# Audio tower layer: token convolution, attention, layer norms, top-2 expert mixture

A Trainium2 kernel in raw Bass, and a series of changes to it. Each change is traced through the code, then its result is given.

The kernel handles 32 sequences as 16 groups of two, in a software pipeline whose iterations run from t = -2 to 17. In each iteration the five engine queues work on groups d = t + 2, c = t + 1, n = t, m = t - 1 and f = t - 2: convolution, first norm with queries, keys and values, attention with gating, experts, and the final fold. The tensor engine writes eight PSUM banks that the scalar and vector engines read; gpsimd does elementwise SBUF work and the sync queue moves data. All order between engines comes from counting semaphores, most of which rise by a fixed number per group. Several float32 operands are split into high and low parts so that products in the float32r matmul format keep their accuracy.

## The inputs

The reference program's inputs, by name, type and shape:

~~~text
x: float32 [32, 256, 128]
L0_tok_filt: float32 [8, 128]
L0_tok_W_k: float32 [1024, 64]
L0_tok_b_k: float32 [64]
L0_attn_Wq: float32 [64, 64]
L0_attn_bq: float32 [64]
L0_attn_Wk: float32 [64, 64]
L0_attn_bk: float32 [64]
L0_attn_Wv: float32 [64, 64]
L0_attn_bv: float32 [64]
L0_attn_Wo: float32 [64, 64]
L0_attn_bo: float32 [64]
L0_ffn_Wg: float32 [64, 8]
L0_ffn_bg: float32 [8]
L0_ffn_bias: float32 [8]
L0_ffn_W1: float32 [8, 64, 128]
L0_ffn_b1: float32 [8, 128]
L0_ffn_W2: float32 [8, 128, 64]
L0_ffn_b2: float32 [8, 64]
~~~

## The kernel

This version passes the check below.

~~~python
from contextlib import ExitStack
import numpy as np
import concourse.bass as bass
from concourse import mybir
F32 = mybir.dt.float32
F32R = mybir.dt.float32r
U32 = mybir.dt.uint32
ALU = mybir.AluOpType
ACT = mybir.ActivationFunctionType
AX = mybir.AxisListType
SEQS, LEN, DIN = 32, 256, 128
TAPS, D = 8, 64
WIN = LEN - TAPS
HALF = WIN // 2
PAIR = 2
GROUPS = SEQS // PAIR
TOK = PAIR * WIN
EXPERTS, HID = 8, 128
EPAIRS = EXPERTS // 2
CHUNKS = 2 * PAIR
VCOLS = PAIR * D + 4
EPS = 1e-5
EXP_LN_SET = 6
KSCALE = D ** -0.5
HTAPS = TAPS // 2
SPAN = WIN + HTAPS
C_BTOK, C_BQ, C_BK, C_BO, C_B1, C_B2, C_FILT, C_BV = 0, 1, 2, 3, 4, 12, 16, 24
NCOLS = 25
R_BG, R_BIAS, R_QK0, R_IOTA = 0, 32, 64, 68
NROWS = 100
K_ID, K_CENTER, K_MEAN, K_FOLD = 0, 128, 256, 384
NCONST = K_FOLD + D
def audio_tower(nc, xt, wtok, cols, const, wqk, wv, wot, rows, bdg, w1, w2, out, weights_dram):
    ctx = ExitStack()
    with ctx:
        def sb(name, shape, dt=F32):
            return ctx.enter_context(nc.sbuf_tensor(name, shape, dt))
        def bank(name):
            return ctx.enter_context(nc.psum_tensor(name, [128, 512], F32))
        def sem(name):
            return ctx.enter_context(nc.semaphore(name))
        wtok_sb = sb("wtok_sb", [128, TAPS, D])
        wconv = sb("wconv", [128, HTAPS, 2, D])
        wconv_hi = sb("wconv_hi", [128, HTAPS, 2 * D], F32R)
        wconv_lo = sb("wconv_lo", [128, HTAPS, 2 * D], F32R)
        col = sb("col", [128, NCOLS])
        row = sb("row", [128, NROWS])
        cst = sb("cst", [128, NCONST])
        bqk = sb("bqk", [128, 1])
        eps = sb("eps", [128, 1])
        warm = sb("warm", [128, 128])
        wqk_sb = sb("wqk_sb", [128, 2 * D])
        wqk_s = sb("wqk_s", [128, 2 * D])
        wqk_hi = sb("wqk_hi", [128, 2 * D], F32R)
        wqk_lo = sb("wqk_lo", [128, 2 * D], F32R)
        wv_sb = sb("wv_sb", [D, D])
        wot_sb = sb("wot_sb", [D, D])
        bv_wide = sb("bv_wide", [D, 128])
        wval = sb("wval", [128, VCOLS])
        bval = sb("bval", [128, VCOLS])
        wg_sb = sb("wg_sb", [128, 2 * EXPERTS])
        w1_sb = sb("w1_sb", [128, EXPERTS, HID])
        w1_hi = sb("w1_hi", [128, EXPERTS, HID], F32R)
        w1_lo = sb("w1_lo", [128, EXPERTS, HID], F32R)
        w2_sb = sb("w2_sb", [HID, EXPERTS, D])
        ident = cst[:, K_ID:K_ID + 128]
        center = cst[:, K_CENTER:K_CENTER + 128]
        meanof = cst[:, K_MEAN:K_MEAN + 128]
        fold = cst[:, K_FOLD:K_FOLD + D]
        x_sb = [sb(f"x{i}", [128, PAIR, LEN]) for i in range(2)]
        x_hi = sb("x_hi", [128, PAIR, LEN], F32R)
        x_lo = sb("x_lo", [128, PAIR, LEN], F32R)
        late = sb("late", [D, PAIR, WIN])
        hsum = sb("hsum", [128, WIN])
        h = [sb(f"h{i}", [128, WIN]) for i in range(2)]
        h2 = [sb(f"h2_{i}", [128, WIN]) for i in range(2)]
        sq = [sb(f"sq{i}", [128, WIN]) for i in range(2)]
        lnv = [sb(f"lnv{i}", [128, WIN]) for i in range(2)]
        rstd = [sb(f"rstd{i}", [128, WIN]) for i in range(2)]
        xn = sb("xn", [128, WIN])
        xn2 = sb("xn2", [128, WIN])
        ts = sb("ts", [128, TOK], F32R)
        xs = [sb(f"xs{i}", [128, TOK], F32R) for i in range(2)]
        qs = sb("qs", [128, TOK], F32R)
        kk = sb("kk", [128, 2, TOK], F32R)
        v_sb = sb("v_sb", [128, 2, VCOLS])
        kmask = sb("kmask", [128, 2, PAIR])
        mask = sb("mask", [128, 2, PAIR])
        nmax = sb("nmax", [128, PAIR, 2])
        psum_p = sb("psum_p", [128, PAIR, 2])
        rsum = sb("rsum", [128, PAIR, 2])
        rmask = sb("rmask", [128, PAIR, 2])
        p_sb = [sb(f"p{b}", [128, 2, WIN]) for b in range(PAIR)]
        pt_sb = [sb(f"pt{b}", [128, 2, WIN]) for b in range(PAIR)]
        lg = sb("lg", [128, CHUNKS, EXPERTS])
        top = sb("top", [128, CHUNKS, 8])
        topi = sb("topi", [128, CHUNKS, 8], U32)
        gbias = sb("gbias", [128, CHUNKS * EXPERTS])
        topf = sb("topf", [128, CHUNKS, 2])
        dlt = sb("dlt", [128, CHUNKS])
        eg = sb("eg", [128, CHUNKS])
        den = sb("den", [128, CHUNKS])
        gw1 = sb("gw1", [128, CHUNKS])
        gw2 = sb("gw2", [128, CHUNKS])
        oh1 = sb("oh1", [128, CHUNKS, EXPERTS])
        oh2 = sb("oh2", [128, CHUNKS, EXPERTS])
        cw1 = sb("cw1", [128, CHUNKS, EXPERTS])
        cw2 = sb("cw2", [128, CHUNKS, EXPERTS])
        cw = sb("cw", [128, EXPERTS, CHUNKS])
        ct_sb = sb("ct_sb", [CHUNKS * EXPERTS, HALF])
        cb = sb("cb", [128, EPAIRS, TOK])
        hid = [sb(f"hid{i}", [128, TOK]) for i in range(4)]
        acc = [sb(f"acc{i}", [128, TOK]) for i in range(2)]
        total = sb("total", [128, TOK])
        bank_h = [bank("bank_h0"), bank("bank_h1")]
        bank_y = [bank("bank_y0"), bank("bank_y1")]
        bank_s = [bank("bank_s0"), bank("bank_s1")]
        bank_a = bank("bank_a")
        bank_b = bank("bank_b")
        par_conv = sem("par_conv")
        par_const = sem("par_const")
        par_attn = sem("par_attn")
        par_moe = sem("par_moe")
        warm_ready = sem("warm_ready")
        set_pool = sem("set_pool")
        set_conv = sem("set_conv")
        set_dve = sem("set_dve")
        set_pe = sem("set_pe")
        passed = sem("passed")
        x_in = [sem("x_in0"), sem("x_in1")]
        o_out = [sem("o_out0"), sem("o_out1")]
        xh_ready = sem("xh_ready")
        xl_ready = sem("xl_ready")
        conv_done = sem("conv_done")
        late_ready = sem("late_ready")
        hsum_ready = sem("hsum_ready")
        h_ready = sem("h_ready")
        cen = [sem("cen1"), sem("cen2")]
        sqr = [sem("sqr1"), sem("sqr2")]
        var = [sem("var1"), sem("var2")]
        lnd = [sem("lnd1"), sem("lnd2")]
        rsd = [sem("rsd1"), sem("rsd2")]
        xn_ready = sem("xn_ready")
        xn2_ready = sem("xn2_ready")
        thi = sem("thi")
        tlo = sem("tlo")
        xhi = sem("xhi")
        xlo = sem("xlo")
        qk_done = sem("qk_done")
        qkh_ready = sem("qkh_ready")
        qkl_ready = sem("qkl_ready")
        k_copied = sem("k_copied")
        v_done = sem("v_done")
        v_ready = sem("v_ready")
        kmask_ready = sem("kmask_ready")
        mask_ready = sem("mask_ready")
        sc_done = sem("sc_done")
        nmax_ready = sem("nmax_ready")
        ex_ready = sem("ex_ready")
        rs_ready = sem("rs_ready")
        rm_ready = sem("rm_ready")
        p_ready = sem("p_ready")
        pt_done = sem("pt_done")
        pt_ready = sem("pt_ready")
        pv_done = sem("pv_done")
        h2_ready = sem("h2_ready")
        gate_done = sem("gate_done")
        topk = sem("topk")
        dlt_ready = sem("dlt_ready")
        eg_ready = sem("eg_ready")
        ct_done = sem("ct_done")
        ct_ready = sem("ct_ready")
        cb_in = [sem("cb_in0"), sem("cb_in1")]
        ct_stored = sem("ct_stored")
        l1_done = sem("l1_done")
        hid_ready = [sem("hid_even"), sem("hid_odd")]
        y_done = sem("y_done")
        acc_ready = sem("acc_ready")
        sum_ready = sem("sum_ready")
        fin_done = sem("fin_done")
        out_ready = sem("out_ready")
        WARMUP = 12
        N_CONV, N_ATTN, N_MOE = 2, 5, 4
        TOPK = 10
        def after(eng, s, value):
            if not isinstance(value, int) or value > 0:
                eng.wait_ge(s, value)
        def hold(eng, s, value):
            eng.wait_ge(s, value)
            eng.sem_inc(passed, 1)
        def after_hold(eng, s, value):
            if not isinstance(value, int) or value > 0:
                hold(eng, s, value)
        def run(iteration):
            for t in range(-2, GROUPS + 2):
                iteration(t, t % 2, t + 2 < GROUPS, -1 <= t < GROUPS - 1, 0 <= t < GROUPS, 1 <= t <= GROUPS, t >= 2)
        def low_parts(eng, dst, src):
            eng.tensor_tensor(dst[D:128, 0:WIN], src[0:D, :], dst[0:D, 0:WIN].bitcast(F32), ALU.subtract)
            return eng.tensor_tensor(dst[0:D, WIN:TOK], src[D:128, :], dst[D:128, WIN:TOK].bitcast(F32),
                                     ALU.subtract)
        def add(eng, m, p):
            eng.wait_ge(acc_ready, 4 * m + p + 1)
            if p == 1:
                after(eng, fin_done, m)
                eng.tensor_tensor(total[:, :], acc[0][:, :], acc[1][:, :], ALU.add).then_inc(sum_ready, 1)
            else:
                eng.wait_ge(sum_ready, 3 * m + p - 1)
                eng.tensor_tensor(total[:, :], total[:, :], acc[p % 2][:, :], ALU.add).then_inc(sum_ready, 1)
        block = ctx.enter_context(nc.Block())
        @block.sync
        def _(sp):
            sp.dma_start(wtok_sb[:, :, :], wtok).then_inc(par_conv, 16)
            sp.dma_start(cst[:, :], const).then_inc(par_const, 16)
            for dst, src in ((wqk_sb[0:D, :], wqk), (wqk_sb[D:128, :], wqk), (wv_sb[:, :], wv), (wot_sb[:, :], wot),
                             (row[:, :], rows)):
                sp.dma_start(dst, src).then_inc(par_attn, 16)
            for dst, src in ((w1_sb[0:D, :, :], w1), (w1_sb[D:128, :, :], w1), (w2_sb[:, :, :], w2),
                             (wg_sb[:, :], bdg)):
                sp.dma_start(dst, src).then_inc(par_moe, 16)
            def store_weights(m):
                hold(sp, ct_ready, m + 1)
                for half in range(2):
                    after_hold(sp, cb_in[half], 32 * m)
                sp.dma_start(weights_dram.rearrange("e (j t) -> (e j) t", j=CHUNKS),
                             ct_sb[:, :]).then_inc(ct_stored, 16)
            def spread(m, half):
                if half == 0:
                    hold(sp, ct_stored, 16 * m + 16)
                    after_hold(sp, acc_ready, 4 * m)
                for s in range(2):
                    src = weights_dram.rearrange("(p s) t -> s p t", s=2)[s:s + 1, 2 * half:2 * half + 2, :]
                    sp.dma_start(cb[s * D:s * D + D, 2 * half:2 * half + 2, :],
                                 src.to_broadcast([D, 2, TOK])).then_inc(cb_in[half], 16)
            def iteration(t, odd, d_, c_, n_, m_, f_):
                d, c, m, f = t + 2, t + 1, t - 1, t - 2
                if d_:
                    after_hold(sp, xh_ready, d - 1)
                    after_hold(sp, xl_ready, d - 1)
                    if not (isinstance(t, int) and d == 0):
                        sp.dma_start(x_sb[odd][:, :, :], xt[d]).then_inc(x_in[odd], 16)
                if m_:
                    store_weights(m)
                if f_:
                    hold(sp, out_ready, f + 1)
                    sp.dma_start(out[f], h2[odd][:, :]).then_inc(o_out[odd], 16)
                if m_:
                    spread(m, 0)
                    spread(m, 1)
                if c_:
                    hold(sp, qkl_ready, 2 * c + 2)
                    sp.dma_start(kk[0:D, :, :].bitcast(F32), kk[D:128, :, :].bitcast(F32)).then_inc(k_copied, 16)
            run(iteration)
            for i in range(2):
                sp.wait_ge(o_out[i], 16 * GROUPS // 2)
        @block.gpsimd
        def _(pool):
            pool.memset(eps[:, :], EPS).then_inc(set_pool, 1)
            def scale(n, b):
                pool.wait_ge(rm_ready, 2 * n + b + 1)
                pool.tensor_tensor(p_sb[b][0:HALF, :, :], p_sb[b][0:HALF, :, :],
                                   rmask[0:HALF, b, :].unsqueeze(2).to_broadcast([HALF, 2, WIN]),
                                   ALU.mult).then_inc(p_ready, 1)
            def iteration(t, odd, d_, c_, n_, m_, f_):
                d, n, m, f = t + 2, t, t - 1, t - 2
                if f_:
                    add(pool, f, 2)
                if n_:
                    scale(n, 0)
                    scale(n, 1)
                if d_:
                    pool.wait_ge(xh_ready, d + 1)
                    pool.tensor_tensor(x_lo[:, :, :], x_sb[odd][:, :, :], x_hi[:, :, :].bitcast(F32),
                                       ALU.subtract).then_inc(xl_ready, 1)
                if m_:
                    add(pool, m, 1)
            run(iteration)
        @block.scalar
        def _(act):
            act.add_instruction(mybir.InstLoadActFuncSet(
                name=nc.get_next_instruction_name(), engine=mybir.EngineType.Activation, ins=[], outs=[],
                act_func_set_id=EXP_LN_SET))
            act.dma_start(col[:, :], cols).then_inc(par_conv, 16)
            act.dma_start(x_sb[0][:, :, :], xt[0]).then_inc(x_in[0], 16)
            def exps(n, b):
                act.wait_ge(nmax_ready, 2 * n + b + 1)
                after(act, pt_done, 2 * n + b - 1)
                after(act, rs_ready, 2 * n + b - 1)
                for i in range(2):
                    last = act.activation(p_sb[b][0:HALF, i, :], bank_s[b][0:HALF, i * WIN:(i + 1) * WIN], ACT.Exp,
                                          bias=nmax[0:HALF, b, i:i + 1], accum_out=psum_p[0:HALF, b, i:i + 1])
                last.then_inc(ex_ready, 1)
            def relu(m, e):
                p, s = e // 2, e % 2
                act.wait_ge(l1_done, 8 * m + e + 1)
                after(act, y_done, 4 * m + p - 1)
                act.activation(hid[2 * (p % 2) + s][:, :], bank_h[s][:, 0:TOK], ACT.Relu,
                               bias=col[:, C_B1 + e:C_B1 + e + 1]).then_inc(hid_ready[s], 1)
            def square(g, which, src):
                act.wait_ge(cen[which], g + 1)
                after(act, var[which], g)
                act.activation(sq[which][:, :], src[:, 0:WIN], ACT.Square).then_inc(sqr[which], 1)
            def rsqrt(g, which, src, used):
                act.wait_ge(var[which], g + 1)
                act.activation(lnv[which][:, :], src[:, WIN:2 * WIN], ACT.Ln, bias=eps[:, :]).then_inc(lnd[which], 1)
                act.wait_ge(lnd[which], g + 1)
                after(act, used, g)
                act.activation(rstd[which][:, :], lnv[which][:, :], ACT.Exp, scale=-0.5).then_inc(rsd[which], 1)
            def high_parts(dst, src):
                act.activation(dst[0:D, 0:WIN], src[0:D, :], ACT.Copy)
                return act.activation(dst[D:128, WIN:TOK], src[D:128, :], ACT.Copy)
            def turned(n, b):
                act.wait_ge(pt_done, 2 * n + b + 1)
                after(act, pv_done, n)
                act.activation(pt_sb[b][0:HALF, :, :], bank_s[b][0:HALF, 0:TOK].rearrange("p (a b) -> p a b", a=2),
                               ACT.Copy).then_inc(pt_ready, 1)
            def later_taps(c):
                act.wait_ge(conv_done, c + 1)
                after(act, hsum_ready, c)
                act.activation(late[:, :, :],
                               bank_a[D:128, 0:PAIR * SPAN].rearrange("p (a b) -> p a b", a=PAIR)[:, :, HTAPS:SPAN],
                               ACT.Identity, bias=col[D:128, C_BTOK:C_BTOK + 1]).then_inc(late_ready, 1)
            def high_queries_keys(c):
                act.wait_ge(qk_done, c + 1)
                after(act, sc_done, 2 * c)
                act.activation(qs[0:D, :], bank_b[0:D, 0:TOK], ACT.Identity, bias=bqk[0:D, :])
                act.activation(kk[D:128, 0, :], bank_b[D:128, 0:TOK], ACT.Identity,
                               bias=bqk[D:128, :]).then_inc(qkh_ready, 1)
            act.wait_ge(par_conv, 16 * N_CONV)
            act.wait_ge(set_pool, 1)
            def iteration(t, odd, d_, c_, n_, m_, f_):
                d, c, n, m = t + 2, t + 1, t, t - 1
                if m_:
                    relu(m, 1)
                if n_:
                    exps(n, 1)
                if m_:
                    relu(m, 2)
                    relu(m, 3)
                if c_:
                    rsqrt(c, 0, bank_b, xn_ready)
                if d_:
                    act.wait_ge(x_in[odd], 8 * (d - odd) + 16)
                    after(act, conv_done, d)
                    act.activation(x_hi[:, :, :], x_sb[odd][:, :, :], ACT.Copy).then_inc(xh_ready, 1)
                if c_:
                    act.wait_ge(xn_ready, c + 1)
                    after(act, qk_done, c)
                    high_parts(ts, xn).then_inc(thi, 1)
                if n_:
                    turned(n, 0)
                    turned(n, 1)
                if m_:
                    relu(m, 4)
                if c_:
                    high_queries_keys(c)
                if n_:
                    square(n, 1, bank_s[0])
                if m_:
                    relu(m, 5)
                if n_:
                    rsqrt(n, 1, bank_s[0], xn2_ready)
                if d_:
                    later_taps(d)
                if n_:
                    act.wait_ge(xn2_ready, n + 1)
                    after(act, l1_done, 8 * (n - 1))
                    high_parts(xs[odd], xn2).then_inc(xhi, 1)
                if m_:
                    relu(m, 6)
                if d_:
                    act.wait_ge(hsum_ready, d + 1)
                    after(act, h2_ready, d - 1)
                    act.activation(h[odd][:, :], hsum[:, :], ACT.Relu).then_inc(h_ready, 1)
                if m_:
                    relu(m, 7)
                if n_:
                    act.wait_ge(dlt_ready, n + 1)
                    act.activation(eg[0:HALF, :], dlt[0:HALF, :], ACT.Exp).then_inc(eg_ready, 1)
                    relu(n, 0)
                if d_:
                    square(d, 0, bank_b)
                if c_:
                    exps(c, 0)
            run(iteration)
        @block.vector
        def _(dve):
            dve.memset(warm[:, :], 0.0).then_inc(warm_ready, 1)
            dve.wait_ge(par_conv, 16 * N_CONV)
            dve.tensor_tensor(wconv[:, :, :, :], wtok_sb[:, :, :].rearrange("p (s f) k -> p f s k", s=2),
                              col[:, C_FILT:C_FILT + TAPS].rearrange("p (s f) -> p f s", s=2).unsqueeze(3)
                              .to_broadcast([128, HTAPS, 2, D]), ALU.mult).then_inc(set_conv, 1)
            dve.wait_ge(set_conv, 1)
            wide_w = wconv[:, :, :, :].rearrange("p f s k -> p f (s k)")
            dve.tensor_copy(wconv_hi[:, :, :], wide_w).then_inc(set_conv, 1)
            dve.wait_ge(set_conv, 2)
            dve.tensor_tensor(wconv_lo[:, :, :], wide_w, wconv_hi[:, :, :].bitcast(F32),
                              ALU.subtract).then_inc(set_conv, 1)
            def attention_parameters():
                dve.wait_ge(par_attn, 16 * N_ATTN)
                dve.tensor_copy(bqk[0:D, :], col[0:D, C_BQ:C_BQ + 1])
                dve.tensor_scalar(bqk[D:128, :], col[D:128, C_BK:C_BK + 1], KSCALE, None, ALU.mult)
                dve.tensor_copy(bv_wide[:, :], col[0:D, C_BV:C_BV + 1].to_broadcast([D, 128]))
                dve.tensor_copy(wqk_s[:, 0:D], wqk_sb[:, 0:D])
                dve.tensor_scalar(wqk_s[:, D:], wqk_sb[:, D:], KSCALE, None, ALU.mult).then_inc(set_dve, 1)
                dve.wait_ge(set_dve, 1)
                dve.tensor_copy(wqk_hi[:, :], wqk_s[:, :])
                dve.memset(wval[:, :], 0.0).then_inc(set_dve, 1)
                dve.wait_ge(set_dve, 2)
                dve.tensor_tensor(wqk_lo[:, :], wqk_s[:, :], wqk_hi[:, :].bitcast(F32), ALU.subtract)
                for j in range(2):
                    rows_j = slice(j * D, j * D + D)
                    dve.tensor_copy(wval[rows_j, 128 + j:129 + j], wqk_sb[rows_j, 0:1])
                    dve.tensor_copy(wval[rows_j, 130 + j:131 + j], wqk_sb[rows_j, D:D + 1])
                dve.tensor_tensor(gbias[:, :], row[:, R_BG:R_BG + 32], row[:, R_BIAS:R_BIAS + 32], ALU.add)
                dve.tensor_copy(bval[:, PAIR * D:VCOLS], row[:, R_QK0:R_QK0 + 4]).then_inc(set_dve, 1)
            def value_weights():
                dve.wait_ge(set_pe, 1)
                for b in range(PAIR):
                    rows_b = slice(b * D, b * D + D)
                    dve.tensor_copy(wval[rows_b, b * D:b * D + D], bank_y[0][rows_b, 0:D])
                    last = dve.tensor_copy(bval[:, b * D:b * D + D], bank_y[0][:, D:2 * D])
                last.then_inc(set_dve, 1)
            def expert_parameters():
                dve.wait_ge(par_moe, 16 * N_MOE)
                dve.tensor_copy(w1_hi[:, :, :], w1_sb[:, :, :]).then_inc(set_dve, 1)
                dve.wait_ge(set_dve, 5)
                dve.tensor_tensor(w1_lo[:, :, :], w1_sb[:, :, :], w1_hi[:, :, :].bitcast(F32),
                                  ALU.subtract).then_inc(set_dve, 1)
            def relu(m, e):
                p, s = e // 2, e % 2
                dve.wait_ge(l1_done, 8 * m + e + 1)
                after(dve, y_done, 4 * m + p - 1)
                dve.tensor_scalar(hid[2 * (p % 2) + s][:, :], bank_h[s][:, 0:TOK],
                                  col[:, C_B1 + e:C_B1 + e + 1], 0.0, ALU.add, ALU.max).then_inc(hid_ready[s], 1)
            def weigh(m, p):
                dve.wait_ge(y_done, 4 * m + p + 1)
                dve.wait_ge(cb_in[p // 2], 32 * m + 32)
                after(dve, sum_ready, 3 * m + (-1, 0, 1, 1)[p])
                dve.scalar_tensor_tensor(out=acc[p % 2][:, :], in0=bank_y[p % 2][:, 0:TOK],
                                         scalar=col[:, C_B2 + p:C_B2 + p + 1], in1=cb[:, p, :], op0=ALU.add,
                                         op1=ALU.mult).then_inc(acc_ready, 1)
            def rowmax(n, b):
                dve.wait_ge(sc_done, 2 * n + b + 1)
                after(dve, ex_ready, 2 * n + b - 1)
                dve.tensor_reduce(nmax[0:HALF, b, :], bank_s[b][0:HALF, 0:TOK].rearrange("p (a b) -> p a b", a=2),
                                  AX.X, ALU.max, negate=True).then_inc(nmax_ready, 1)
            def recip(n, b):
                dve.wait_ge(ex_ready, 2 * n + b + 1)
                after(dve, p_ready, 2 * n + b - 1)
                dve.reciprocal(rsum[0:HALF, b, :], psum_p[0:HALF, b, :]).then_inc(rs_ready, 1)
                dve.wait_ge(rs_ready, 2 * n + b + 1)
                dve.wait_ge(mask_ready, n + 1)
                dve.tensor_tensor(rmask[0:HALF, b, :], rsum[0:HALF, b, :], mask[0:HALF, :, b],
                                  ALU.mult).then_inc(rm_ready, 1)
            T = slice(0, HALF)
            def by_chunk(a):
                return a.rearrange("p (a b) -> p a b", a=CHUNKS)
            def wide(a):
                return a.unsqueeze(2).to_broadcast([HALF, CHUNKS, EXPERTS])
            def seen(m, k):
                dve.wait_ge(topk, TOPK * m + k)
            def logits(m):
                dve.wait_ge(gate_done, m + 1)
                dve.tensor_tensor(lg[T, :, :].rearrange("p (b i) e -> p i b e", b=PAIR),
                                  bank_s[0][T, 0:CHUNKS * EXPERTS].rearrange("p (i b e) -> p i b e", i=2, b=PAIR),
                                  gbias[T, :].rearrange("p (i b e) -> p i b e", i=2, b=PAIR), ALU.add).then_inc(topk, 1)
            def largest(m):
                hold(dve, topk, TOPK * m + 1)
                for j in range(CHUNKS):
                    last = dve.max(top[T, j, :], lg[T, j, :])
                last.then_inc(topk, 1)
            def difference(m):
                seen(m, 2)
                dve.tensor_tensor(dlt[T, :], top[T, :, 1], top[T, :, 0], ALU.subtract).then_inc(dlt_ready, 1)
            def indices(m):
                for j in range(CHUNKS):
                    last = dve.max_index(topi[T, j, :], top[T, j, :], lg[T, j, :])
                last.then_inc(topk, 1)
            def denominator(m):
                seen(m, 3)
                dve.tensor_copy(topf[T, :, :], topi[T, :, 0:2]).then_inc(topk, 1)
                dve.wait_ge(eg_ready, m + 1)
                dve.tensor_scalar(den[T, :], eg[T, :], 1.0, None, ALU.add).then_inc(topk, 1)
            def one_hot(m):
                iota = by_chunk(row[T, R_IOTA:R_IOTA + 32])
                seen(m, 5)
                dve.reciprocal(gw1[T, :], den[T, :]).then_inc(topk, 1)
                dve.tensor_tensor(oh1[T, :, :], iota, wide(topf[T, :, 0]), ALU.is_equal)
                dve.tensor_tensor(oh2[T, :, :], iota, wide(topf[T, :, 1]), ALU.is_equal).then_inc(topk, 1)
            def weights(m):
                seen(m, 6)
                dve.tensor_tensor(gw2[T, :], eg[T, :], gw1[T, :], ALU.mult).then_inc(topk, 1)
                seen(m, 7)
                dve.tensor_tensor(cw1[T, :, :], oh1[T, :, :], wide(gw1[T, :]), ALU.mult)
            def second_weight(m):
                seen(m, 8)
                dve.tensor_tensor(cw2[T, :, :], oh2[T, :, :], wide(gw2[T, :]), ALU.mult).then_inc(topk, 1)
            def both_weights(m):
                seen(m, 9)
                after(dve, ct_done, m)
                dve.tensor_tensor(cw[T, :, :].rearrange("p e j -> p j e"), cw1[T, :, :], cw2[T, :, :],
                                  ALU.add).then_inc(topk, 1)
            def both_taps(c):
                dve.wait_ge(late_ready, c + 1)
                after(dve, h_ready, c)
                for b in range(PAIR):
                    last = dve.tensor_tensor(hsum[b * D:b * D + D, :], bank_a[0:D, b * SPAN:b * SPAN + WIN],
                                             late[:, b, :], ALU.add)
                last.then_inc(hsum_ready, 1)
            def keep_weights(m):
                dve.wait_ge(ct_done, m + 1)
                after(dve, ct_stored, 16 * m)
                dve.tensor_copy(ct_sb[:, :], bank_a[0:CHUNKS * EXPERTS, WIN:WIN + HALF]).then_inc(ct_ready, 1)
            def normalise(c):
                dve.wait_ge(rsd[0], c + 1)
                after(dve, v_done, c)
                after(dve, tlo, c)
                dve.tensor_tensor(xn[:, :], bank_b[:, 0:WIN], rstd[0][:, :], ALU.mult).then_inc(xn_ready, 1)
            def normalise_2(n):
                dve.wait_ge(rsd[1], n + 1)
                after(dve, gate_done, n)
                after(dve, xlo, n)
                dve.tensor_tensor(xn2[:, :], bank_s[0][:, 0:WIN], rstd[1][:, :], ALU.mult).then_inc(xn2_ready, 1)
            def keep_values(c):
                dve.wait_ge(v_done, c + 1)
                after(dve, pv_done, c)
                dve.tensor_tensor(v_sb[0:HALF, :, :],
                                  bank_s[1][0:HALF, 0:2 * VCOLS].rearrange("p (a b) -> p a b", a=2),
                                  bval[0:HALF, :].unsqueeze(1).to_broadcast([HALF, 2, VCOLS]),
                                  ALU.add).then_inc(v_ready, 1)
            def low_queries(c):
                dve.wait_ge(qkh_ready, c + 1)
                dve.scalar_tensor_tensor(out=qs[D:128, :], in0=bank_b[0:D, 0:TOK], scalar=bqk[0:D, :],
                                         in1=qs[0:D, :].bitcast(F32), op0=ALU.add,
                                         op1=ALU.subtract).then_inc(qkl_ready, 1)
            def low_keys(c):
                dve.wait_ge(qkh_ready, c + 1)
                dve.scalar_tensor_tensor(out=kk[D:128, 1, :], in0=bank_b[D:128, 0:TOK], scalar=bqk[D:128, :],
                                         in1=kk[D:128, 0, :].bitcast(F32), op0=ALU.add,
                                         op1=ALU.subtract).then_inc(qkl_ready, 1)
            def masks(c):
                dve.wait_ge(v_ready, c + 1)
                dve.tensor_scalar(kmask[0:HALF, :, :], v_sb[0:HALF, :, 130:132], 0.0, None,
                                  ALU.not_equal).then_inc(kmask_ready, 1)
                dve.wait_ge(kmask_ready, c + 1)
                dve.scalar_tensor_tensor(out=mask[0:HALF, :, :], in0=v_sb[0:HALF, :, 128:130], scalar=0.0,
                                         in1=kmask[0:HALF, :, :], op0=ALU.not_equal,
                                         op1=ALU.mult).then_inc(mask_ready, 1)
            def iteration(t, odd, d_, c_, n_, m_, f_):
                d, c, n, m, f = t + 2, t + 1, t, t - 1, t - 2
                if f_:
                    weigh(f, 3)
                if m_:
                    keep_weights(m)
                if f_:
                    add(dve, f, 3)
                if n_:
                    recip(n, 1)
                if c_:
                    normalise(c)
                if f_:
                    dve.wait_ge(fin_done, f + 1)
                    dve.tensor_tensor(h2[odd][:, :], bank_a[:, 0:WIN], h2[odd][:, :], ALU.add).then_inc(out_ready, 1)
                if c_:
                    dve.wait_ge(thi, c + 1)
                    low_parts(dve, ts, xn).then_inc(tlo, 1)
                    if isinstance(t, int) and c == 0:
                        value_weights()
                if n_:
                    dve.wait_ge(pv_done, n + 1)
                    after(dve, o_out[odd], 8 * (n - odd))
                    dve.scalar_tensor_tensor(out=h2[odd][:, :], in0=bank_s[0][:, 0:WIN], scalar=col[:, C_BO:C_BO + 1],
                                             in1=h[odd][:, :], op0=ALU.add, op1=ALU.add).then_inc(h2_ready, 1)
                if c_:
                    low_queries(c)
                    low_keys(c)
                    if isinstance(t, int) and c == 0:
                        expert_parameters()
                if m_:
                    weigh(m, 0)
                    weigh(m, 1)
                if c_:
                    keep_values(c)
                if n_:
                    normalise_2(n)
                if c_:
                    masks(c)
                if d_:
                    both_taps(d)
                    if isinstance(t, int) and d == 0:
                        attention_parameters()
                if n_:
                    logits(n)
                    dve.wait_ge(xhi, n + 1)
                    low_parts(dve, xs[odd], xn2).then_inc(xlo, 1)
                    largest(n)
                    difference(n)
                    indices(n)
                if c_:
                    rowmax(c, 0)
                if n_:
                    denominator(n)
                if m_:
                    weigh(m, 2)
                if n_:
                    one_hot(n)
                if c_:
                    rowmax(c, 1)
                if n_:
                    weights(n)
                    second_weight(n)
                if c_:
                    recip(c, 0)
                if n_:
                    both_weights(n)
            run(iteration)
        @block.tensor
        def _(pe):
            def bounded(groups):
                return min(groups, GROUPS) if isinstance(groups, int) else groups
            def conv(c, steps):
                passes = [(w, x, j) for w, x in ((wconv_hi, x_hi), (wconv_lo, x_hi), (wconv_hi, x_lo))
                          for j in range(HTAPS)]
                for k in steps:
                    w, x, j = passes[k]
                    if k == 0:
                        pe.wait_ge(xh_ready, c + 1)
                        after(pe, hsum_ready, c)
                        after(pe, ct_ready, c - 2)
                        after(pe, out_ready, c - 3)
                    if isinstance(c, int) and c == 0 and k == HTAPS:
                        pe.wait_ge(set_conv, 3)
                    if k == 2 * HTAPS:
                        pe.wait_ge(xl_ready, c + 1)
                    last = pe.matmul(bank_a[:, 0:PAIR * SPAN].rearrange("p (a b) -> p a b", a=PAIR), w[:, j, :],
                                     x[:, :, j:j + SPAN], start=(k == 0), stop=(k == len(passes) - 1))
                if len(passes) - 1 in steps:
                    last.then_inc(conv_done, 1)
            def scores(n, b):
                pe.wait_ge(k_copied, 16 * n + 16)
                pe.wait_ge(qkl_ready, 2 * n + 2)
                if b == 0:
                    after(pe, topk, TOPK * (n - 1) + 1)
                else:
                    pe.wait_ge(v_ready, n + 1)
                for i in range(2):
                    for part in range(2):
                        last = pe.matmul(bank_s[b][0:HALF, i * WIN:(i + 1) * WIN],
                                         qs[:, b * WIN + i * HALF:b * WIN + (i + 1) * HALF],
                                         kk[:, part, b * WIN:(b + 1) * WIN], start=(part == 0), stop=(part == 1))
                last.then_inc(sc_done, 1)
            def turn_p(n, b):
                pe.wait_ge(p_ready, 2 * n + b + 1)
                for j in range(2):
                    for i in range(2):
                        at = j * WIN + i * HALF
                        last = pe.transpose(bank_s[b][0:HALF, at:at + HALF],
                                            p_sb[b][0:HALF, i, j * HALF:(j + 1) * HALF], ident[0:HALF, 0:HALF])
                last.then_inc(pt_done, 1)
            def turn_weights(m):
                pe.wait_ge(topk, TOPK * m + TOPK)
                pe.wait_ge(hsum_ready, bounded(m + 3))
                if isinstance(m, int) and m + 2 >= GROUPS:
                    pe.wait_ge(ct_ready, m)
                pe.transpose(bank_a[0:CHUNKS * EXPERTS, WIN:WIN + HALF], cw[0:HALF, :, :].rearrange("p e j -> p (e j)"),
                             ident[0:HALF, 0:HALF]).then_inc(ct_done, 1)
            def hidden(m, par, e):
                if e == 0:
                    pe.wait_ge(xhi, m + 1)
                    pe.wait_ge(xlo, m + 1)
                after(pe, hid_ready[e % 2], 4 * m + e // 2)
                pe.matmul(bank_h[e % 2][:, 0:TOK], w1_hi[:, e, :], xs[par][:, :], start=True, stop=False)
                pe.matmul(bank_h[e % 2][:, 0:TOK], w1_lo[:, e, :], xs[par][:, :], start=False,
                          stop=True).then_inc(l1_done, 1)
            def expert_out(m, p):
                pe.wait_ge(hid_ready[0], 4 * m + p + 1)
                pe.wait_ge(hid_ready[1], 4 * m + p + 1)
                after(pe, acc_ready, 4 * m + p - 1)
                for s in range(2):
                    last = pe.matmul(bank_y[p % 2][s * D:s * D + D, 0:TOK], w2_sb[:, 2 * p + s, :],
                                     hid[2 * (p % 2) + s][:, :], start=True, stop=True)
                last.then_inc(y_done, 1)
            def centre(g, which, dst, src):
                pe.matmul(dst[:, 0:WIN], center, src[:, :], start=True, stop=True).then_inc(cen[which], 1)
            def variance(g, which, dst):
                pe.wait_ge(sqr[which], g + 1)
                pe.matmul(dst[:, WIN:2 * WIN], meanof, sq[which][:, :], start=True, stop=True).then_inc(var[which], 1)
            def parameter_products():
                pe.wait_ge(par_attn, 16 * N_ATTN)
                pe.wait_ge(set_dve, 3)
                for b in range(PAIR):
                    pe.matmul(bank_y[0][b * D:b * D + D, 0:D], wv_sb[:, :], wot_sb[:, :], start=True, stop=True)
                pe.matmul(bank_y[0][:, D:2 * D], bv_wide[:, :], wot_sb[:, :], start=True, stop=True).then_inc(set_pe, 1)
            pe.wait_ge(warm_ready, 1)
            for _ in range(WARMUP):
                pe.matmul(bank_h[0][:, 0:128], warm[:, :], warm[:, :], start=True, stop=True)
            pe.wait_ge(set_conv, 2)
            def fold_halves(f):
                pe.wait_ge(sum_ready, 3 * f + 3)
                pe.wait_ge(hsum_ready, bounded(f + 4))
                pe.wait_ge(ct_ready, bounded(f + 2))
                if isinstance(f, int) and f + 3 >= GROUPS:
                    pe.wait_ge(out_ready, f)
                for b in range(PAIR):
                    last = pe.matmul(bank_a[b * D:b * D + D, 0:WIN], fold, total[:, b * WIN:(b + 1) * WIN],
                                     start=True, stop=True)
                last.then_inc(fin_done, 1)
            def first_centre(c, par):
                if isinstance(c, int) and c == 0:
                    pe.wait_ge(par_const, 16)
                pe.wait_ge(h_ready, c + 1)
                after(pe, qkl_ready, 2 * c)
                centre(c, 0, bank_b, h[par])
            def attend(n):
                pe.wait_ge(pt_ready, 2 * n + 2)
                for j in range(2):
                    for b in range(PAIR):
                        last = pe.matmul(bank_s[0][b * D:b * D + D, 0:WIN], v_sb[0:HALF, j, b * D:b * D + D],
                                         pt_sb[b][0:HALF, j, :], start=(j == 0), stop=(j == 1))
                last.then_inc(pv_done, 1)
            def queries_keys(c):
                pe.wait_ge(thi, c + 1)
                pe.wait_ge(tlo, c + 1)
                pe.matmul(bank_b[:, 0:TOK], wqk_hi[:, :], ts[:, :], start=True, stop=False)
                pe.matmul(bank_b[:, 0:TOK], wqk_lo[:, :], ts[:, :], start=False, stop=True).then_inc(qk_done, 1)
            def values(c):
                if isinstance(c, int) and c == 0:
                    pe.wait_ge(set_dve, 4)
                pe.wait_ge(xn_ready, c + 1)
                after(pe, pt_ready, 2 * c)
                for i in range(2):
                    last = pe.matmul(bank_s[1][0:HALF, i * VCOLS:(i + 1) * VCOLS], xn[:, i * HALF:(i + 1) * HALF],
                                     wval[:, :], start=True, stop=True)
                last.then_inc(v_done, 1)
            def iteration(t, odd, d_, c_, n_, m_, f_):
                d, c, n, m, f = t + 2, t + 1, t, t - 1, t - 2
                even = 1 - odd
                if c_:
                    first_centre(c, even)
                if n_:
                    scores(n, 1)
                if m_:
                    hidden(m, even, 1)
                if f_:
                    expert_out(f, 3)
                if c_:
                    variance(c, 0, bank_b)
                if m_:
                    hidden(m, even, 2)
                    hidden(m, even, 3)
                    turn_weights(m)
                    expert_out(m, 0)
                if n_:
                    turn_p(n, 0)
                if f_:
                    fold_halves(f)
                if m_:
                    expert_out(m, 1)
                if n_:
                    turn_p(n, 1)
                if m_:
                    hidden(m, even, 4)
                if d_:
                    conv(d, range(0, 2))
                if c_:
                    if isinstance(t, int) and c == 0:
                        parameter_products()
                    queries_keys(c)
                if n_:
                    attend(n)
                if d_:
                    conv(d, range(2, 4))
                if m_:
                    hidden(m, even, 5)
                if d_:
                    conv(d, range(4, 6))
                if n_:
                    pe.wait_ge(h2_ready, n + 1)
                    centre(n, 1, bank_s[0], h2[odd])
                if d_:
                    conv(d, range(6, 10))
                if n_:
                    variance(n, 1, bank_s[0])
                if c_:
                    values(c)
                if d_:
                    conv(d, range(10, 12))
                if m_:
                    hidden(m, even, 6)
                    hidden(m, even, 7)
                if n_:
                    pe.wait_ge(xn2_ready, n + 1)
                    if isinstance(t, int) and n == 0:
                        pe.wait_ge(par_moe, 16 * N_MOE)
                        pe.wait_ge(set_dve, 6)
                    for i in range(2):
                        last = pe.matmul(bank_s[0][0:HALF, i * 16:i * 16 + 16], xn2[:, i * HALF:(i + 1) * HALF],
                                         wg_sb[:, :], start=True, stop=True)
                    last.then_inc(gate_done, 1)
                if m_:
                    expert_out(m, 2)
                if c_:
                    scores(c, 0)
                if n_:
                    hidden(n, odd, 0)
            run(iteration)
def constants():
    half = np.arange(128) // D
    same = (half[:, None] == half[None, :]).astype(np.float32)
    eye = np.eye(128, dtype=np.float32)
    return np.concatenate([eye, eye - same / D, same / D, np.tile(np.eye(D, dtype=np.float32), (2, 1))],
                          axis=1).astype(np.float32)
NAMES = ("x", "L0_tok_filt", "L0_tok_W_k", "L0_tok_b_k", "L0_attn_Wq", "L0_attn_bq", "L0_attn_Wk", "L0_attn_bk",
         "L0_attn_Wv", "L0_attn_bv", "L0_attn_Wo", "L0_attn_bo", "L0_ffn_Wg", "L0_ffn_bg", "L0_ffn_bias",
         "L0_ffn_W1", "L0_ffn_b1", "L0_ffn_W2", "L0_ffn_b2")
def kernel(x, L0_tok_filt, L0_tok_W_k, L0_tok_b_k, L0_attn_Wq, L0_attn_bq, L0_attn_Wk, L0_attn_bk, L0_attn_Wv,
           L0_attn_bv, L0_attn_Wo, L0_attn_bo, L0_ffn_Wg, L0_ffn_bg, L0_ffn_bias, L0_ffn_W1, L0_ffn_b1, L0_ffn_W2,
           L0_ffn_b2):
    import concourse.bacc as bacc
    from concourse.bass_utils import run_bass_kernel_spmd
    a = {k: np.asarray(v) for k, v in zip(NAMES, (
        x, L0_tok_filt, L0_tok_W_k, L0_tok_b_k, L0_attn_Wq, L0_attn_bq, L0_attn_Wk, L0_attn_bk, L0_attn_Wv,
        L0_attn_bv, L0_attn_Wo, L0_attn_bo, L0_ffn_Wg, L0_ffn_bg, L0_ffn_bias, L0_ffn_W1, L0_ffn_b1, L0_ffn_W2,
        L0_ffn_b2))}
    def diagonal(w):
        out = np.zeros((2 * D, 2 * w.shape[1]), w.dtype)
        out[0:D, 0:w.shape[1]] = w
        out[D:, w.shape[1]:] = w
        return out
    def twice(v):
        return np.concatenate([v, v]).reshape(128, 1)
    cols = np.concatenate([
        twice(a["L0_tok_b_k"]), twice(a["L0_attn_bq"]), twice(a["L0_attn_bk"]), twice(a["L0_attn_bo"]),
        a["L0_ffn_b1"].T, a["L0_ffn_b2"].reshape(EPAIRS, 128).T, a["L0_tok_filt"].T, twice(a["L0_attn_bv"])], axis=1)
    qk0 = [a["L0_attn_bq"][0:1]] * 2 + [a["L0_attn_bk"][0:1]] * 2
    rows = np.concatenate([a["L0_ffn_bg"]] * CHUNKS + [a["L0_ffn_bias"]] * CHUNKS + qk0
                          + [np.arange(EXPERTS, dtype=np.float32)] * CHUNKS)
    arrays = {
        "xt": a["x"].reshape(GROUPS, PAIR, LEN, DIN).transpose(0, 3, 1, 2),
        "wtok": a["L0_tok_W_k"].reshape(TAPS, DIN, D).transpose(1, 0, 2),
        "cols": cols,
        "const": constants(),
        "wqk": np.concatenate([a["L0_attn_Wq"].T, a["L0_attn_Wk"].T], axis=1),
        "wv": a["L0_attn_Wv"],
        "wot": a["L0_attn_Wo"].T,
        "rows": np.tile(rows, (128, 1)),
        "bdg": diagonal(a["L0_ffn_Wg"]),
        "w1": a["L0_ffn_W1"].transpose(1, 0, 2),
        "w2": a["L0_ffn_W2"].transpose(1, 0, 2),
    }
    arrays = {k: np.ascontiguousarray(v) for k, v in arrays.items()}
    nc = bacc.Bacc("TRN2", target_bir_lowering=False, num_devices=1)
    aps = [nc.dram_tensor(k, v.shape, F32, kind="ExternalInput").ap() for k, v in arrays.items()]
    out = nc.dram_tensor("out", [GROUPS, 128, WIN], F32, kind="ExternalOutput").ap()
    weights_dram = nc.dram_tensor("weights", [EXPERTS, TOK], F32).ap()
    audio_tower(nc, *aps, out, weights_dram)
    r = run_bass_kernel_spmd(nc, [arrays], core_ids=[0])
    return r.results[0]["out"].reshape(SEQS, D, WIN).transpose(0, 2, 1)
~~~

## The check

Each version is built for the chip and then run in the instruction-level simulator with its race detector on. The run must end, and the outputs must be finite and agree with the reference within bounds. A version can fail by a data race (a PSUM bank conflict among them), a semaphore race, a deadlock, NaN or inf, wrong values, a read of memory that it has not written, or a refusal by the build. The simulator fills memory that was never written with NaN and refuses most reads of bytes that still belong to an earlier tile.

## Change 1, to the kernel above

~~~diff
--- before.py
+++ after.py
@@ -692,8 +692,10 @@
                     pe.matmul(bank_y[0][b * D:b * D + D, 0:D], wv_sb[:, :], wot_sb[:, :], start=True, stop=True)
                 pe.matmul(bank_y[0][:, D:2 * D], bv_wide[:, :], wot_sb[:, :], start=True, stop=True).then_inc(set_pe, 1)
             pe.wait_ge(warm_ready, 1)
-            for _ in range(WARMUP):
-                pe.matmul(bank_h[0][:, 0:128], warm[:, :], warm[:, :], start=True, stop=True)
+            def keep_busy(dst, count):
+                for _ in range(count):
+                    pe.matmul(dst[:, 0:128], warm[:, :], warm[:, :], start=True, stop=True)
+            keep_busy(bank_h[0], WARMUP)
             pe.wait_ge(set_conv, 2)
             def fold_halves(f):
                 pe.wait_ge(sum_ready, 3 * f + 3)
@@ -735,6 +737,8 @@
             def iteration(t, odd, d_, c_, n_, m_, f_):
                 d, c, n, m, f = t + 2, t + 1, t, t - 1, t - 2
                 even = 1 - odd
+                if c == 0:
+                    keep_busy(bank_y[1], 9)
                 if c_:
                     first_centre(c, even)
                 if n_:
@@ -743,19 +747,29 @@
                     hidden(m, even, 1)
                 if f_:
                     expert_out(f, 3)
+                if c == 0:
+                    keep_busy(bank_y[1], 2)
                 if c_:
                     variance(c, 0, bank_b)
+                if c == 0:
+                    keep_busy(bank_y[1], 6)
                 if m_:
                     hidden(m, even, 2)
                     hidden(m, even, 3)
                     turn_weights(m)
                     expert_out(m, 0)
+                if n == 0:
+                    keep_busy(bank_y[1], 7)
                 if n_:
                     turn_p(n, 0)
+                if f == GROUPS - 1:
+                    keep_busy(bank_b, 6)
                 if f_:
                     fold_halves(f)
                 if m_:
                     expert_out(m, 1)
+                if n == 0:
+                    keep_busy(bank_y[1], 2)
                 if n_:
                     turn_p(n, 1)
                 if m_:
@@ -765,6 +779,8 @@
                 if c_:
                     if isinstance(t, int) and c == 0:
                         parameter_products()
+                    if c == 1:
+                        keep_busy(bank_y[1], 2)
                     queries_keys(c)
                 if n_:
                     attend(n)
@@ -788,6 +804,8 @@
                 if m_:
                     hidden(m, even, 6)
                     hidden(m, even, 7)
+                if n >= GROUPS - 2 and n_:
+                    keep_busy(bank_s[1], 5)
                 if n_:
                     pe.wait_ge(xn2_ready, n + 1)
                     if isinstance(t, int) and n == 0:
@@ -797,8 +815,12 @@
                         last = pe.matmul(bank_s[0][0:HALF, i * 16:i * 16 + 16], xn2[:, i * HALF:(i + 1) * HALF],
                                          wg_sb[:, :], start=True, stop=True)
                     last.then_inc(gate_done, 1)
+                if m == GROUPS - 1:
+                    keep_busy(bank_b, 14)
                 if m_:
                     expert_out(m, 2)
+                if c == 0:
+                    keep_busy(bank_y[1], 9)
                 if c_:
                     scores(c, 0)
                 if n_:
~~~

The change wraps the warm-up matmuls in `keep_busy` and adds batches of throwaway matmuls, in early and late iterations, that write `bank_y[1]`, `bank_b` and `bank_s[1]`. Two things are to be checked: whether `bank_s[1]` holds nothing still to be read by `keep_values` when `keep_busy(bank_s[1], 5)` runs, and whether every reader of `bank_b` has finished before the `keep_busy(bank_b, ...)` batches of the last iterations.

In iteration t = 14, `values(c)` for c = 15 writes columns 0 to 263 of `bank_s[1]` and raises `v_done` to 16. The reader is `keep_values(15)` on the vector engine, which waits for `v_done` 16 and `pv_done` 15 and then raises `v_ready`. Behind `values(15)` the tensor queue holds `hidden(m, even, 6)` and `hidden(m, even, 7)`, which wait only on `hid_ready`. Then n = 14 meets `n >= GROUPS - 2 and n_`, and five matmuls write `dst[:, 0:128]`. The first tensor wait for `v_ready` 16 is in `scores(15, 1)`, one iteration later.

So nothing orders these writes after the `keep_values(15)` read. The Trainium skill's PSUM page says two engines on one bank and quadrant at once raise an error. A batch that lands first replaces the values in columns 0 to 127 with zeros, because `warm` is zero.

`bank_b` is last read by `low_queries(15)` and `low_keys(15)`. `scores(15, 0)` waits for `qkl_ready` 32 in t = 14, ahead of the batches of t = 16 and 17. That place holds; `bank_s[1]` is overwritten while still unread.

Verdict: it fails with a data race.

Result: the version failed with a data race.

~~~text
PsumBankConflict: PSUM bank conflict (core 0): DVE READ(bank_s1) and the earlier PE WRITE(bank_s1) both use PSUM bank 5, partitions 0-31, and nothing orders them: the earlier instruction is PE instruction #1075 and engine DVE is only synchronized with PE instructions through #1066. Two engines may not access one 2048-byte PSUM bank within the same 32-partition quadrant at the same time, reads included and whether or not their bytes overlap (here partitions 0-127 on PE and 0-123 on DVE): the bank is one single-ported RAM per partition and the hardware does not arbitrate. On trn2 the NEFF runs to completion and NRT reports TRAINIUM_NC_ERROR_TYPE_PSUM_COLLISION (NRT_EXEC_COMPLETED_WITH_ERR, code 1004), a colliding read can return corrupted data and a colliding Activation or DVE write is mostly dropped; measured for every pairing of a PE write, an Activation read or write and a DVE read or write in one block, clean across quadrants and across banks. Order the two with a semaphore wait, or put them on different banks. (neuron-cc's scheduler fences such pairs, in a pass concourse does not run; Tile serializes the accesses to each PSUM bank.)
[cut]
~~~

## Change 2, to the kernel above

This one passes the check and is taken as given; a later change starts from it.

~~~diff
--- before.py
+++ after.py
@@ -692,8 +692,10 @@
                     pe.matmul(bank_y[0][b * D:b * D + D, 0:D], wv_sb[:, :], wot_sb[:, :], start=True, stop=True)
                 pe.matmul(bank_y[0][:, D:2 * D], bv_wide[:, :], wot_sb[:, :], start=True, stop=True).then_inc(set_pe, 1)
             pe.wait_ge(warm_ready, 1)
-            for _ in range(WARMUP):
-                pe.matmul(bank_h[0][:, 0:128], warm[:, :], warm[:, :], start=True, stop=True)
+            def keep_busy(dst, count):
+                for _ in range(count):
+                    pe.matmul(dst[:, 0:128], warm[:, :], warm[:, :], start=True, stop=True)
+            keep_busy(bank_h[0], WARMUP)
             pe.wait_ge(set_conv, 2)
             def fold_halves(f):
                 pe.wait_ge(sum_ready, 3 * f + 3)
@@ -735,6 +737,8 @@
             def iteration(t, odd, d_, c_, n_, m_, f_):
                 d, c, n, m, f = t + 2, t + 1, t, t - 1, t - 2
                 even = 1 - odd
+                if c == 0:
+                    keep_busy(bank_y[1], 9)
                 if c_:
                     first_centre(c, even)
                 if n_:
@@ -743,19 +747,29 @@
                     hidden(m, even, 1)
                 if f_:
                     expert_out(f, 3)
+                if c == 0:
+                    keep_busy(bank_y[1], 2)
                 if c_:
                     variance(c, 0, bank_b)
+                if c == 0:
+                    keep_busy(bank_y[1], 6)
                 if m_:
                     hidden(m, even, 2)
                     hidden(m, even, 3)
                     turn_weights(m)
                     expert_out(m, 0)
+                if n == 0:
+                    keep_busy(bank_y[1], 7)
                 if n_:
                     turn_p(n, 0)
+                if f == GROUPS - 1:
+                    keep_busy(bank_b, 6)
                 if f_:
                     fold_halves(f)
                 if m_:
                     expert_out(m, 1)
+                if n == 0:
+                    keep_busy(bank_y[1], 2)
                 if n_:
                     turn_p(n, 1)
                 if m_:
@@ -765,6 +779,8 @@
                 if c_:
                     if isinstance(t, int) and c == 0:
                         parameter_products()
+                    if c == 1:
+                        keep_busy(bank_y[1], 2)
                     queries_keys(c)
                 if n_:
                     attend(n)
@@ -788,6 +804,9 @@
                 if m_:
                     hidden(m, even, 6)
                     hidden(m, even, 7)
+                if n_ and n >= GROUPS - 2:
+                    pe.wait_ge(qkl_ready, 2 * GROUPS)
+                    keep_busy(bank_b, 5)
                 if n_:
                     pe.wait_ge(xn2_ready, n + 1)
                     if isinstance(t, int) and n == 0:
@@ -797,8 +816,12 @@
                         last = pe.matmul(bank_s[0][0:HALF, i * 16:i * 16 + 16], xn2[:, i * HALF:(i + 1) * HALF],
                                          wg_sb[:, :], start=True, stop=True)
                     last.then_inc(gate_done, 1)
+                if m == GROUPS - 1:
+                    keep_busy(bank_b, 14)
                 if m_:
                     expert_out(m, 2)
+                if c == 0:
+                    keep_busy(bank_y[1], 9)
                 if c_:
                     scores(c, 0)
                 if n_:
~~~

## Change 3, to the kernel above

~~~diff
--- before.py
+++ after.py
@@ -549,18 +549,20 @@
             def iteration(t, odd, d_, c_, n_, m_, f_):
                 d, c, n, m, f = t + 2, t + 1, t, t - 1, t - 2
                 if f_:
-                    weigh(f, 3)
+                    weigh(f, 2)
                 if m_:
                     keep_weights(m)
                 if f_:
+                    weigh(f, 3)
+                if n_:
+                    recip(n, 1)
+                if f_:
                     add(dve, f, 3)
-                if n_:
-                    recip(n, 1)
                 if c_:
                     normalise(c)
                 if f_:
                     dve.wait_ge(fin_done, f + 1)
-                    dve.tensor_tensor(h2[odd][:, :], bank_a[:, 0:WIN], h2[odd][:, :], ALU.add).then_inc(out_ready, 1)
+                    dve.tensor_tensor(h2[odd][:, :], bank_s[1][:, 0:WIN], h2[odd][:, :], ALU.add).then_inc(out_ready, 1)
                 if c_:
                     dve.wait_ge(thi, c + 1)
                     low_parts(dve, ts, xn).then_inc(tlo, 1)
@@ -600,8 +602,6 @@
                     rowmax(c, 0)
                 if n_:
                     denominator(n)
-                if m_:
-                    weigh(m, 2)
                 if n_:
                     one_hot(n)
                 if c_:
@@ -627,7 +627,6 @@
                         pe.wait_ge(xh_ready, c + 1)
                         after(pe, hsum_ready, c)
                         after(pe, ct_ready, c - 2)
-                        after(pe, out_ready, c - 3)
                     if isinstance(c, int) and c == 0 and k == HTAPS:
                         pe.wait_ge(set_conv, 3)
                     if k == 2 * HTAPS:
@@ -660,8 +659,7 @@
             def turn_weights(m):
                 pe.wait_ge(topk, TOPK * m + TOPK)
                 pe.wait_ge(hsum_ready, bounded(m + 3))
-                if isinstance(m, int) and m + 2 >= GROUPS:
-                    pe.wait_ge(ct_ready, m)
+                after(pe, ct_ready, m)
                 pe.transpose(bank_a[0:CHUNKS * EXPERTS, WIN:WIN + HALF], cw[0:HALF, :, :].rearrange("p e j -> p (e j)"),
                              ident[0:HALF, 0:HALF]).then_inc(ct_done, 1)
             def hidden(m, par, e):
@@ -697,12 +695,9 @@
             pe.wait_ge(set_conv, 2)
             def fold_halves(f):
                 pe.wait_ge(sum_ready, 3 * f + 3)
-                pe.wait_ge(hsum_ready, bounded(f + 4))
-                pe.wait_ge(ct_ready, bounded(f + 2))
-                if isinstance(f, int) and f + 3 >= GROUPS:
-                    pe.wait_ge(out_ready, f)
+                pe.wait_ge(pt_ready, bounded(f + 3) * 2)
                 for b in range(PAIR):
-                    last = pe.matmul(bank_a[b * D:b * D + D, 0:WIN], fold, total[:, b * WIN:(b + 1) * WIN],
+                    last = pe.matmul(bank_s[1][b * D:b * D + D, 0:WIN], fold, total[:, b * WIN:(b + 1) * WIN],
                                      start=True, stop=True)
                 last.then_inc(fin_done, 1)
             def first_centre(c, par):
@@ -728,6 +723,7 @@
                     pe.wait_ge(set_dve, 4)
                 pe.wait_ge(xn_ready, c + 1)
                 after(pe, pt_ready, 2 * c)
+                after(pe, out_ready, c - 2)
                 for i in range(2):
                     last = pe.matmul(bank_s[1][0:HALF, i * VCOLS:(i + 1) * VCOLS], xn[:, i * HALF:(i + 1) * HALF],
                                      wval[:, :], start=True, stop=True)
@@ -742,6 +738,7 @@
                 if m_:
                     hidden(m, even, 1)
                 if f_:
+                    expert_out(f, 2)
                     expert_out(f, 3)
                 if c_:
                     variance(c, 0, bank_b)
@@ -749,27 +746,29 @@
                     hidden(m, even, 2)
                     hidden(m, even, 3)
                     turn_weights(m)
+                if n_:
+                    turn_p(n, 0)
+                    turn_p(n, 1)
+                if m_:
                     expert_out(m, 0)
-                if n_:
-                    turn_p(n, 0)
+                    expert_out(m, 1)
+                if n_:
+                    attend(n)
                 if f_:
                     fold_halves(f)
                 if m_:
-                    expert_out(m, 1)
-                if n_:
-                    turn_p(n, 1)
-                if m_:
                     hidden(m, even, 4)
                 if d_:
                     conv(d, range(0, 2))
                 if c_:
-                    if isinstance(t, int) and c == 0:
+                    if c == 0:
                         parameter_products()
                     queries_keys(c)
-                if n_:
-                    attend(n)
                 if d_:
                     conv(d, range(2, 4))
+                if n_:
+                    pe.wait_ge(h2_ready, n + 1)
+                    centre(n, 1, bank_s[0], h2[odd])
                 if m_:
                     hidden(m, even, 5)
                 if d_:
~~~

The change moves the fold from `bank_a` to `bank_s[1]`, delays `weigh` of pair 2 by one iteration, adds an `expert_out` call for that pair there, and reorders the tensor queue, inserting a `centre` call after `conv(d, range(2, 4))`. Two things are to be checked: whether `cen[1]` rises once per group, with `bank_s[0]` unwritten while `square` reads it, and whether `fold_halves` and `values` each find `bank_s[1]` fully read.

The diff adds `centre(n, 1, bank_s[0], h2[odd])` after `conv(d, range(2, 4))`, and the kernel's existing call after `conv(d, range(4, 6))` stays. Each call ends in `.then_inc(cen[which], 1)`, so `cen[1]` rises twice per group. At n = 0, `square(n, 1, bank_s[0])` waits for `cen[1]` 1, which the first call supplies. `m_` is false there, so two convolution matmuls follow and then the second `centre`, whose `h2_ready` 1 is already met. It rewrites columns 0 to 247 of `bank_s[0]` on all 128 partitions, and no wait orders it against the scalar read. The Trainium skill's PSUM page makes such an overlap in one bank and quadrant a hardware error.

For `bank_s[1]`, `fold_halves(f)` waits for `pt_ready` 2n + 2, raised after `turned(n, 1)` has read the bank, and in the last two iterations, where the last read is that of the fold before, its wait for `sum_ready` 3f + 3, raised by the vector engine behind that read, covers it. `values(c)` waits for `out_ready` c - 2 = f + 1, raised by the fold's reader. That place holds.

A second fault is that `expert_out(m, 2)` remains beside `expert_out(f, 2)`, giving five `y_done` per group. Its first repeat is in t = 2, after the overlap in t = 0.

Verdict: it fails with a data race.

Result: the version failed with a data race.

~~~text
PsumBankConflict: PSUM bank conflict (core 0): Activation READ(bank_s0) and the earlier PE WRITE(bank_s0) both use PSUM bank 4, partitions 0-31, and nothing orders them: the earlier instruction is PE instruction #77 and engine Activation is only synchronized with PE instructions through #74. Two engines may not access one 2048-byte PSUM bank within the same 32-partition quadrant at the same time, reads included and whether or not their bytes overlap (here partitions 0-127 on PE and 0-127 on Activation): the bank is one single-ported RAM per partition and the hardware does not arbitrate. On trn2 the NEFF runs to completion and NRT reports TRAINIUM_NC_ERROR_TYPE_PSUM_COLLISION (NRT_EXEC_COMPLETED_WITH_ERR, code 1004), a colliding read can return corrupted data and a colliding Activation or DVE write is mostly dropped; measured for every pairing of a PE write, an Activation read or write and a DVE read or write in one block, clean across quadrants and across banks. Order the two with a semaphore wait, or put them on different banks. (neuron-cc's scheduler fences such pairs, in a pass concourse does not run; Tile serializes the accesses to each PSUM bank.)
[cut]
~~~

## Change 4, on top of change 2

~~~diff
--- before.py
+++ after.py
@@ -804,9 +804,6 @@
                 if m_:
                     hidden(m, even, 6)
                     hidden(m, even, 7)
-                if n_ and n >= GROUPS - 2:
-                    pe.wait_ge(qkl_ready, 2 * GROUPS)
-                    keep_busy(bank_b, 5)
                 if n_:
                     pe.wait_ge(xn2_ready, n + 1)
                     if isinstance(t, int) and n == 0:
~~~

The change deletes the five throwaway matmuls into `bank_b` issued when `n >= GROUPS - 2`, together with the `qkl_ready` wait in front of them. Two things are to be checked: whether the remaining waits order the last reads of `bank_b` before `keep_busy(bank_b, 14)` and `keep_busy(bank_b, 6)`, and whether `xn2_ready` alone protects the gate matmuls that write `bank_s[0]` in those iterations.

`bank_b` serves group 15 for the last time in iteration t = 14, since `c_` is false from t = 15. `square`, `rsqrt` and `normalise` read it before `queries_keys(15)`, which waits for `thi` and `tlo` 16. `high_queries_keys(15)` then reads it and raises `qkh_ready` to 16; `low_queries(15)` and `low_keys(15)` wait for that and raise `qkl_ready` to 31 and 32. `scores(15, 0)`, still in t = 14, has `pe.wait_ge(qkl_ready, 2 * n + 2)`, which is 32. The batch of 14 is issued in t = 16 and the batch of 6 in t = 17, both behind that wait, so every read is over.

The gate matmuls write columns 0 to 31 of `bank_s[0]`. Its earlier readers each release the next step: `turned` through `pt_ready` to `attend`, the `h2` update through `h2_ready` to `centre`, `square` through `sqr` to `variance`, and the `ACT.Ln` read through `lnd` and `rsd` to `normalise_2`. `normalise_2(n)` is the last reader before the gate matmuls and raises `xn2_ready` to n + 1, the value awaited. Afterwards `scores(15, 0)` waits for `topk` 141, raised by `logits(14)`. Each bank is fully read before it is rewritten.

Verdict: it passes the check.

Result: the version passed the check.
